# Semaphore allocation expressions tidied in all four phases of a fused tokenizer, linear attention, causal attention and mixture-of-experts kernel

A Trainium2 kernel in raw Bass, reviewed for correctness before it was run.

## The reference

~~~python
import numpy as np
import jax
import jax.numpy as jnp
def _softmax(x, axis=-1):
    return jax.nn.softmax(x, axis=axis)
def _gelu(x):
    return jax.nn.gelu(x, approximate=True)
def _silu(x):
    return jax.nn.silu(x)
def _sigmoid(x):
    return jax.nn.sigmoid(x)
def _layernorm(x, axis=-1, eps=1e-05):
    m = jnp.mean(x, axis=axis, keepdims=True)
    v = jnp.var(x, axis=axis, keepdims=True)
    return (x - m) / jnp.sqrt(v + eps)
def _scatter_add(tgt, idx, src, axis=0):
    return tgt.at[idx].add(src)
def _segment_sum(src, seg, n):
    return jax.ops.segment_sum(src, seg, n)
kernel_name = 'mk_vit_tower_d1_tok_img256_r4_b861c9'
def setup_inputs(seed: int=0):
    np.random.seed(seed)
    _w = jnp.asarray
    def _rec_inputs():
        import jax
        import jax.numpy as jnp
        _rk = jax.random.key(seed)
        x = -0.000125008 + 0.999885 * jax.random.normal(jax.random.fold_in(_rk, 1), (128, 64, 64, 64), jnp.float32)
        return x
    x = _rec_inputs()
    def _L0_tok_setup():
        import jax, jax.numpy as jnp
        import numpy as np
        B, C, H, W = (32, 64, 64, 64)
        STRIDE, HEADS = (4, 8)
        def _ln(x, w, b):
            mu = x.mean(-1, keepdims=True)
            var = ((x - mu) ** 2).mean(-1, keepdims=True)
            return (x - mu) * jax.lax.rsqrt(var + 1e-05) * w + b
        key = jax.random.key(seed)
        ks = jax.random.split(key, 4)
        return {'features': jax.random.normal(ks[0], (B, C, H, W), dtype=jnp.float32), 'ln_q_w': jnp.ones((C,), jnp.float32), 'ln_q_b': jnp.zeros((C,), jnp.float32), 'Wq': jax.random.normal(ks[1], (C, C), dtype=jnp.float32) * 0.02, 'ln_kv_w': jnp.ones((C,), jnp.float32), 'ln_kv_b': jnp.zeros((C,), jnp.float32), 'Wkv': jax.random.normal(ks[2], (2 * C, C), dtype=jnp.float32) * 0.02, 'proj_w': jax.random.normal(ks[3], (C, C), dtype=jnp.float32) * 0.02, 'proj_b': jnp.zeros((C,), jnp.float32), 'conv_stride': STRIDE, 'num_heads': HEADS}
    _L0_tok_all = _L0_tok_setup()
    _L0_tok_in = {k: v for k, v in _L0_tok_all.items() if k in ('ln_q_w', 'ln_q_b', 'Wq', 'ln_kv_w', 'ln_kv_b', 'Wkv', 'proj_w', 'proj_b')}
    del _L0_tok_all
    def _L0_attn_setup():
        import math
        import jax, jax.numpy as jnp
        import numpy as np
        EPS_DIV = 1e-07
        EPS_NORM = 1e-12
        def _l2_normalize(x, axis):
            n = jnp.sqrt(jnp.sum(x * x, axis=axis, keepdims=True))
            return x / jnp.maximum(n, EPS_NORM)
        key = jax.random.key(seed)
        ks = jax.random.split(key, 5)
        b, N, C = (8, 1024, 64)
        x = jax.random.normal(ks[0], (b, N, C), dtype=jnp.float32)
        W_qkv = jax.random.normal(ks[1], (C, 3 * C), dtype=jnp.float32) * (1.0 / math.sqrt(C))
        b_qkv = jax.random.normal(ks[2], (3 * C,), dtype=jnp.float32) * 0.02
        W_out = jax.random.normal(ks[3], (C, C), dtype=jnp.float32) * (1.0 / math.sqrt(C))
        b_out = jax.random.normal(ks[4], (C,), dtype=jnp.float32) * 0.02
        return {'x': x, 'W_qkv': W_qkv, 'b_qkv': b_qkv, 'W_out': W_out, 'b_out': b_out}
    _L0_attn_all = _L0_attn_setup()
    _L0_attn_in = {k: v for k, v in _L0_attn_all.items() if k in ('W_qkv', 'b_qkv', 'W_out', 'b_out')}
    del _L0_attn_all
    def _L0_ffn_setup():
        import jax, jax.numpy as jnp
        import numpy as np
        B, T, C = (64, 96, 64)
        NH, NKV = (4, 2)
        HD = C // NH
        NREP = NH // NKV
        NE, TOPK = (8, 2)
        HID = int(8 / 3 * C)
        EPS_RMS = 1e-06
        def _rope_tables(t_len):
            inv_freq = 1.0 / 10000.0 ** (np.arange(0, HD, 2, dtype=np.float32) / HD)
            t = np.arange(t_len, dtype=np.float32)
            freqs = np.outer(t, inv_freq)
            emb = np.concatenate([freqs, freqs], axis=-1)
            return (jnp.asarray(np.cos(emb)), jnp.asarray(np.sin(emb)))
        def _rotate_half(x):
            h = x.shape[-1] // 2
            return jnp.concatenate([-x[..., h:], x[..., :h]], axis=-1)
        def _rmsnorm(v, w):
            return v * jax.lax.rsqrt(jnp.mean(v * v, axis=-1, keepdims=True) + EPS_RMS) * w
        key = jax.random.key(seed)
        ks = jax.random.split(key, 10)
        s = lambda k, shape: jax.random.normal(k, shape, jnp.float32) * 0.02
        return {'x': jax.random.normal(ks[0], (B, T, C), jnp.float32), 'ln1_w': jnp.ones((C,), jnp.float32), 'ln2_w': jnp.ones((C,), jnp.float32), 'wq': s(ks[1], (NH * HD, C)), 'wk': s(ks[2], (NKV * HD, C)), 'wv': s(ks[3], (NKV * HD, C)), 'wo': s(ks[4], (C, C)), 'router_w': s(ks[5], (NE, C)), 'w1': s(ks[6], (NE, HID, C)), 'w2': s(ks[7], (NE, C, HID)), 'w3': s(ks[8], (NE, HID, C))}
    _L0_ffn_all = _L0_ffn_setup()
    _L0_ffn_in = {k: v for k, v in _L0_ffn_all.items() if k in ('ln1_w', 'ln2_w', 'wq', 'wk', 'wv', 'wo', 'router_w', 'w1', 'w2', 'w3')}
    del _L0_ffn_all
    return {'x': x, 'L0_tok_ln_q_w': _L0_tok_in['ln_q_w'], 'L0_tok_ln_q_b': _L0_tok_in['ln_q_b'], 'L0_tok_Wq': _L0_tok_in['Wq'], 'L0_tok_ln_kv_w': _L0_tok_in['ln_kv_w'], 'L0_tok_ln_kv_b': _L0_tok_in['ln_kv_b'], 'L0_tok_Wkv': _L0_tok_in['Wkv'], 'L0_tok_proj_w': _L0_tok_in['proj_w'], 'L0_tok_proj_b': _L0_tok_in['proj_b'], 'L0_attn_W_qkv': _L0_attn_in['W_qkv'], 'L0_attn_b_qkv': _L0_attn_in['b_qkv'], 'L0_attn_W_out': _L0_attn_in['W_out'], 'L0_attn_b_out': _L0_attn_in['b_out'], 'L0_ffn_ln1_w': _L0_ffn_in['ln1_w'], 'L0_ffn_ln2_w': _L0_ffn_in['ln2_w'], 'L0_ffn_wq': _L0_ffn_in['wq'], 'L0_ffn_wk': _L0_ffn_in['wk'], 'L0_ffn_wv': _L0_ffn_in['wv'], 'L0_ffn_wo': _L0_ffn_in['wo'], 'L0_ffn_router_w': _L0_ffn_in['router_w'], 'L0_ffn_w1': _L0_ffn_in['w1'], 'L0_ffn_w2': _L0_ffn_in['w2'], 'L0_ffn_w3': _L0_ffn_in['w3']}
def reference(x, L0_tok_ln_q_w, L0_tok_ln_q_b, L0_tok_Wq, L0_tok_ln_kv_w, L0_tok_ln_kv_b, L0_tok_Wkv, L0_tok_proj_w, L0_tok_proj_b, L0_attn_W_qkv, L0_attn_b_qkv, L0_attn_W_out, L0_attn_b_out, L0_ffn_ln1_w, L0_ffn_ln2_w, L0_ffn_wq, L0_ffn_wk, L0_ffn_wv, L0_ffn_wo, L0_ffn_router_w, L0_ffn_w1, L0_ffn_w2, L0_ffn_w3):
    import jax
    import jax.numpy as jnp
    def _L0_tok_ref(features, ln_q_w, ln_q_b, Wq, ln_kv_w, ln_kv_b, Wkv, proj_w, proj_b, conv_stride, num_heads):
        import jax, jax.numpy as jnp
        import numpy as np
        B, C, H, W = (32, 64, 64, 64)
        STRIDE, HEADS = (4, 8)
        def _ln(x, w, b):
            mu = x.mean(-1, keepdims=True)
            var = ((x - mu) ** 2).mean(-1, keepdims=True)
            return (x - mu) * jax.lax.rsqrt(var + 1e-05) * w + b
        s = conv_stride
        b, c, hh, ww = features.shape
        h, w = (hh // s, ww // s)
        hw, n, d = (h * w, s * s, c // num_heads)
        scale = c ** (-0.5)
        x = features.reshape(b, c, h, s, w, s)
        reduce_feats = x.mean((3, 5)).reshape(b, c, hw).transpose(0, 2, 1)
        unf = x.transpose(0, 1, 2, 4, 3, 5).reshape(b, c, hw, n).transpose(0, 2, 3, 1)
        q = _ln(reduce_feats, ln_q_w, ln_q_b) @ Wq.T
        q = q.reshape(b, hw, num_heads, d).transpose(0, 2, 1, 3)
        kv = _ln(unf, ln_kv_w, ln_kv_b) @ Wkv.T
        kv = kv.reshape(b, hw, n, 2, num_heads, d).transpose(3, 0, 4, 1, 2, 5)
        k, v = (kv[0], kv[1])
        attn = jax.nn.softmax(jnp.einsum('bhpd,bhpnd->bhpn', q * scale, k), axis=-1)
        aggre = jnp.einsum('bhpn,bhpnd->bhpd', attn, v)
        aggre = aggre.transpose(0, 2, 1, 3).reshape(b, hw, c)
        return reduce_feats + aggre @ proj_w.T + proj_b
    def _L0_attn_ref(x, W_qkv, b_qkv, W_out, b_out):
        import math
        import jax, jax.numpy as jnp
        import numpy as np
        EPS_DIV = 1e-07
        EPS_NORM = 1e-12
        def _l2_normalize(x, axis):
            n = jnp.sqrt(jnp.sum(x * x, axis=axis, keepdims=True))
            return x / jnp.maximum(n, EPS_NORM)
        b, N, C = x.shape
        qkv = x @ W_qkv + b_qkv
        q, k, v = jnp.split(qkv, 3, axis=2)
        q = q - jnp.mean(q, axis=2, keepdims=True)
        k = k - jnp.mean(k, axis=2, keepdims=True)
        q2 = q * q
        k2 = k * k
        q2s = jnp.sum(q2, axis=2, keepdims=True)
        k2s = jnp.sum(k2, axis=2, keepdims=True)
        k2 = _l2_normalize(k2 / (k2s + EPS_DIV), axis=-2)
        q2 = _l2_normalize(q2 / (q2s + EPS_DIV), axis=-1)
        kv = jnp.einsum('bnc,bnd->bcd', k2, v)
        t2 = jnp.einsum('bnc,bcd->bnd', q2, kv) / math.sqrt(N)
        attn = v + t2
        return attn @ W_out + b_out
    def _L0_ffn_ref(x, ln1_w, ln2_w, wq, wk, wv, wo, router_w, w1, w2, w3):
        import jax, jax.numpy as jnp
        import numpy as np
        B, T, C = (64, 96, 64)
        NH, NKV = (4, 2)
        HD = C // NH
        NREP = NH // NKV
        NE, TOPK = (8, 2)
        HID = int(8 / 3 * C)
        EPS_RMS = 1e-06
        def _rope_tables(t_len):
            inv_freq = 1.0 / 10000.0 ** (np.arange(0, HD, 2, dtype=np.float32) / HD)
            t = np.arange(t_len, dtype=np.float32)
            freqs = np.outer(t, inv_freq)
            emb = np.concatenate([freqs, freqs], axis=-1)
            return (jnp.asarray(np.cos(emb)), jnp.asarray(np.sin(emb)))
        def _rotate_half(x):
            h = x.shape[-1] // 2
            return jnp.concatenate([-x[..., h:], x[..., :h]], axis=-1)
        def _rmsnorm(v, w):
            return v * jax.lax.rsqrt(jnp.mean(v * v, axis=-1, keepdims=True) + EPS_RMS) * w
        Bx, Tx, Cx = x.shape
        h = _rmsnorm(x, ln1_w)
        q = (h @ wq.T).reshape(Bx, Tx, NH, HD).transpose(0, 2, 1, 3)
        k = (h @ wk.T).reshape(Bx, Tx, NKV, HD).transpose(0, 2, 1, 3)
        v = (h @ wv.T).reshape(Bx, Tx, NKV, HD).transpose(0, 2, 1, 3)
        cos, sin = _rope_tables(Tx)
        cos, sin = (cos[None, None], sin[None, None])
        q = q * cos + _rotate_half(q) * sin
        k = k * cos + _rotate_half(k) * sin
        k = jnp.repeat(k, NREP, axis=1)
        v = jnp.repeat(v, NREP, axis=1)
        scores = jnp.einsum('bhtd,bhsd->bhts', q, k) / jnp.sqrt(jnp.float32(HD))
        causal = jnp.tril(jnp.ones((Tx, Tx), dtype=bool))
        scores = jnp.where(causal[None, None], scores, jnp.float32(-1e+30))
        att = jax.nn.softmax(scores, axis=-1)
        y = jnp.einsum('bhts,bhsd->bhtd', att, v).transpose(0, 2, 1, 3).reshape(Bx, Tx, Cx)
        x = x + y @ wo.T
        flat = _rmsnorm(x, ln2_w).reshape(-1, Cx)
        probs = jax.nn.softmax(flat @ router_w.T, axis=-1)
        tp, ti = jax.lax.top_k(probs, TOPK)
        tp = tp / (jnp.sum(tp, axis=-1, keepdims=True) + 1e-09)
        weights = jnp.sum(tp[..., None] * jax.nn.one_hot(ti, NE, dtype=flat.dtype), axis=1)
        out = jnp.zeros_like(flat)
        for e in range(NE):
            hh = jax.nn.silu(flat @ w1[e].T) * (flat @ w3[e].T)
            out = out + weights[:, e:e + 1] * (hh @ w2[e].T)
        return x + out.reshape(Bx, Tx, Cx)
    h = _L0_tok_ref(x, L0_tok_ln_q_w, L0_tok_ln_q_b, L0_tok_Wq, L0_tok_ln_kv_w, L0_tok_ln_kv_b, L0_tok_Wkv, L0_tok_proj_w, L0_tok_proj_b, 4, 8)
    h = h + _L0_attn_ref(_layernorm(h, axis=-1), L0_attn_W_qkv, L0_attn_b_qkv, L0_attn_W_out, L0_attn_b_out)
    h = h + _L0_ffn_ref(_layernorm(h, axis=-1), L0_ffn_ln1_w, L0_ffn_ln2_w, L0_ffn_wq, L0_ffn_wk, L0_ffn_wv, L0_ffn_wo, L0_ffn_router_w, L0_ffn_w1, L0_ffn_w2, L0_ffn_w3)
    return h
_drawn_inputs = setup_inputs
def setup_inputs(seed=0):
    import zlib
    import numpy as np
    out = dict(_drawn_inputs(seed))
    spreads = {'L0_tok_ln_q_w': (1.0, 0.6),
     'L0_tok_ln_q_b': (0.0, 0.8),
     'L0_tok_ln_kv_w': (1.0, 0.6),
     'L0_tok_ln_kv_b': (0.0, 0.307),
     'L0_tok_proj_b': (0.0, 0.1),
     'L0_ffn_ln1_w': (1.0, 0.6),
     'L0_ffn_ln2_w': (1.0, 0.6)}
    factors = {'L0_tok_Wq': 8.0,
     'L0_attn_b_out': 4.676,
     'L0_ffn_wq': 8.0,
     'L0_ffn_wk': 8.0,
     'L0_ffn_wv': 6.884,
     'L0_ffn_wo': 4.413,
     'L0_ffn_router_w': 8.0,
     'L0_ffn_w1': 8.0,
     'L0_ffn_w2': 8.0,
     'L0_ffn_w3': 8.0}
    for name, (base, spread) in spreads.items():
        noise = np.random.default_rng([zlib.crc32(name.encode()), seed]).standard_normal(out[name].shape)
        drawn = base * np.exp(spread * noise) if base else spread * noise
        out[name] = jnp.asarray(drawn.astype(out[name].dtype))
    for name, factor in factors.items():
        out[name] = (out[name] * factor).astype(out[name].dtype)
    return out
~~~

## The kernel before

This version passed the check below.

Parts that the change does not touch are left out, as marked.

~~~python
from contextlib import ExitStack
import concourse.bass as bass
from concourse import mybir
F32 = mybir.dt.float32
F32R = mybir.dt.float32r
BF16 = mybir.dt.bfloat16
ALU = mybir.AluOpType
ACT = mybir.ActivationFunctionType
AX = mybir.AxisListType
IMAGES, CH, SIDE, PATCH, HEADS = 128, 64, 64, 4, 8
PAIRS = IMAGES // 2
PIX = SIDE * SIDE
NPATCH = PIX // PATCH ** 2
CHUNKS = PIX // 512
LN_EPS = 1e-5
def columns(*parts):
    at, out = 0, {}
    for name, width in parts:
        out[name] = at
        at += width
    out["end"] = at
    return out
A_W = columns(("wkv", 128), ("wv_swapped", 128), ("proj", 128), ("wq", 128), ("lnkv_w", 1), ("lnkv_b", 1),
              ("lnq_w", 1), ("lnq_b", 1), ("proj_b", 1))
A_C = columns(("centre", 128), ("mean", 128), ("mean0", 32), ("mean1", 32), ("head0", 32), ("head1", 32),
              ("spread", CHUNKS * 128))
GROUPS = PAIRS // 2
DIV_EPS, NORM_EPS = 1e-7, 1e-12
B_W = columns(("wqkv", 192), ("wv_t", 128), ("w_out", 64), ("bv_rep", 128), ("bias", 192), ("b_out", 64))
B_C = columns(("ident", 128), ("centre", 128), ("ones", 1))
RMS_EPS = 1e-6
C_W = columns(("w_in", 448), ("wo", 128), ("router", 16), ("ln1_w", 1), ("ln2_w", 1))
C_C = columns(("ident", 128), ("mask", 1024), ("rope_q", 256), ("rope_kc", 256), ("rope_ks", 256), ("lower", 64))
EXPERTS, HIDDEN = 8, int(8 / 3 * 64)
TAIL = HIDDEN - 128
PER_TAIL = 128 // TAIL
TAIL_EXPERTS = [list(range(e, min(e + PER_TAIL, EXPERTS))) for e in range(0, EXPERTS, PER_TAIL)]
UNITS = len(TAIL_EXPERTS) + EXPERTS
D_W = columns(("w1", UNITS * 128), ("w3", UNITS * 128), ("w2", 2 * EXPERTS * 64))
def new_semaphore(nc, held, name):
    held.append(nc.alloc_semaphore(name=name))
    return held[-1]
def tokenize_phase(nc, held, x, wpack, cpack, h1_out):
    with ExitStack() as ctx:
        def sb(name, shape, dt=F32):
            return ctx.enter_context(nc.sbuf_tensor(name, shape, dt))
        def sem(name):
            return (new_semaphore(nc, held, name))
        wsb = sb("a_wsb", [128, A_W["end"]])
        csb = sb("a_csb", [128, A_C["end"]])
        def w(name, width):
            return wsb[:, A_W[name]:A_W[name] + width]
        def c(name, width):
            return csb[:, A_C[name]:A_C[name] + width]
        kv_fold = sb("a_kv_fold", [128, 128])
        kv_w = sb("a_kv_w", [128, 128])
        spread_heads = sb("a_spread_heads", [128, CHUNKS * 128], F32R)
        v_bias = sb("a_v_bias", [128, 1])
        proj_bias = sb("a_proj_bias", [128, 1])
        lnq_w16 = sb("a_lnq_w16", [128, 1])
        eps = sb("a_eps", [128, 1])
        LNV = sb("a_lnv", [128, 512])
        LNQ = sb("a_lnq", [128, NPATCH])
        X = [sb(f"a_x{k}", [128, PIX]) for k in range(4)]
        XSQ = [sb(f"a_xsq{k}", [128, PIX]) for k in range(2)]
        T1 = sb("a_pool1", [128, PIX // 2])
        T2 = sb("a_pool2", [128, PIX // 4])
        T3 = sb("a_pool3", [128, PIX // 8])
        SUM = [sb(f"a_sum{k}", [128, NPATCH]) for k in range(4)]
        CEN = sb("a_cen", [128, NPATCH])
        CSQ = sb("a_csq", [128, NPATCH])
        SDQ = sb("a_sdq", [128, NPATCH])
        RSQ = sb("a_rsq", [128, NPATCH])
        XN = sb("a_xn", [128, NPATCH])
        XA = sb("a_xa", [128, NPATCH])
        Q = [sb(f"a_q{k}", [128, NPATCH]) for k in range(2)]
        PROD = sb("a_prod", [128, PIX])
        MSQ = sb("a_msq", [128, 512])
        VAR = sb("a_var", [128, 512])
        SDP = sb("a_sdp", [128, 512])
        RSTD = [sb(f"a_rstd{k}", [128, 512]) for k in range(2)]
        LG = sb("a_lg", [128, 512])
        MX = sb("a_mx", [128, 32])
        LS = sb("a_ls", [128, 512])
        EX = sb("a_ex", [128, 512])
        ZS = sb("a_zs", [128, 32])
        RZ = sb("a_rz", [128, 32])
        ER = sb("a_er", [128, 512])
        WT = sb("a_wt", [128, 512])
        WHI = sb("a_whi", [128, 512], F32R)
        WLO = sb("a_wlo", [128, 512], F32R)
        WBC = [sb(f"a_wbc{k}", [128, 512]) for k in range(2)]
        VW = [sb(f"a_vw{k}", [128, 512]) for k in range(2)]
        AG = [sb(f"a_ag{k}", [128, NPATCH]) for k in range(2)]
        PJ = sb("a_pj", [128, NPATCH])
        H1 = [sb(f"a_h1_{k}", [128, NPATCH]) for k in range(2)]
        def bank(name):
            return ctx.enter_context(nc.psum_tensor(name, [128, 512], F32))
        pK = [bank("a_pk0"), bank("a_pk1")]
        pV = [bank("a_pv0"), bank("a_pv1")]
        pB0, pMU, pEX, pM = (bank(n) for n in ("a_pb0", "a_pmu", "a_pex", "a_pm"))
        pB = [pB0, pEX]
        pL = pMU
        names = ("consts_loaded prep_dve prep_pe prep_act prep_pool k_ready v_ready wbc_ready prod_ready log_ready vw_ready "
                 "ag_ready wbc_copied stats_ready mean_ready varq_ready qproj_ready pj_mm xsq_ready sum_step "
                 "sum_ready er_ready cen_ready rsq_ready xn_ready csq_ready lnq_ready lnv_ready xa_ready q_ready msq_ready "
                 "var_ready sdp_ready rstd_ready logit_ready max_ready shift_ready exp_ready z_ready rz_ready "
                 "wt_ready whi_ready wlo_ready pj_ready h1_ready").split()
        S = {n: sem("a_" + n) for n in names}
        x_loaded = [sem(f"a_x_loaded{k}") for k in range(4)]
        h1_stored = [sem(f"a_h1_stored{k}") for k in range(2)]
        LAG = 2
        x_view = x.rearrange("(i m) c h w -> i (m c) (h w)", m=2)
# ... lines 114 to 477 left out
                        if g > LAG:
                            value_sums(t - 1, u + 3, g - LAG - 1)
                    if has(t + 1):
                        if g == 0:
                            q_centre(t + 1, (u + 1) % 4)
                        if g == 5:
                            q_norm(t + 1)
                if has(t - 1):
                    value_sums(t - 1, u + 3, CHUNKS - 1)
                if has(t):
                    softmax_logits(t, u)
                    softmax_weights(t)
                    weights_lo(t)
            run_steps(dve, step)
            h1_sum(PAIRS - 1, 3)
def linear_attention_phase(nc, held, h1, wpack, cpack, h2_out):
    with ExitStack() as ctx:
        def sb(name, shape, dt=F32):
            return ctx.enter_context(nc.sbuf_tensor("b_" + name, shape, dt))
        wsb = sb("wsb", [128, B_W["end"]])
        csb = sb("csb", [128, B_C["end"]])
        def w(name, width):
            return wsb[:, B_W[name]:B_W[name] + width]
        def c(name, width):
            return csb[:, B_C[name]:B_C[name] + width]
        w_raw = sb("w_raw", [128, 256])
        w_mid = sb("w_mid", [128, 256])
        w_mean = sb("w_mean", [128, 2])
        w_all = sb("w_all", [128, 256])
        bias = sb("bias", [128, 256])
        b_mean = sb("b_mean", [128, 2])
        w_out16 = sb("w_out16", [128, 64])
        eps = sb("eps", [128, 1])
        H = [sb(f"h{k}", [128, 512]) for k in range(4)]
        HT = [sb(f"ht{k}", [128, 512]) for k in range(2)]
        HSQ = sb("hsq", [128, 512])
        S1, S2, M2, V0, V1 = (sb(n, [128, 8]) for n in ("s1", "s2", "m2", "v0", "v1"))
        SD1 = sb("sd1", [128, 8])
        RSTD = sb("rstd", [128, 8])
        QKV = [sb(f"qkv{k}", [128, 4, 4, 128]) for k in range(4)]
        Q2 = sb("q2", [128, 512])
        K2 = sb("k2", [128, 512])
        SS, SE, F = (sb(n, [128, 16]) for n in ("ss", "se", "f"))
        Q2N = [sb(f"q2n{k}", [128, 512]) for k in range(2)]
        K2N = [sb(f"k2n{k}", [128, 512]) for k in range(2)]
        VOH = [sb(f"voh{k}", [128, 512]) for k in range(2)]
        Q2S = sb("q2s", [128, 512])
        K2S = [sb(f"k2s{k}", [128, 512]) for k in range(2)]
        NQ = sb("nq", [128, 8])
        NQM = [sb(f"nqm{k}", [128, 8]) for k in range(2)]
        SDQ, RQ = sb("sdq", [128, 8]), sb("rq", [128, 8])
        QT = sb("qt", [128, 512])
        KVD = sb("kvd", [128, 2, 128])
        NKM, SDK, RK = (sb(n, [128, 2]) for n in ("nkm", "sdk", "rk"))
        MX = sb("mx", [128, 2, 128])
        O1 = sb("o1", [128, 512])
        H2 = [sb(f"h2_{k}", [128, 512]) for k in range(2)]
        def bank(name):
            return ctx.enter_context(nc.psum_tensor("b_" + name, [128, 512], F32))
        pT, pQT, pKV, pOUT = (bank(n) for n in ("pt", "pqt", "pkv", "pout"))
        pQ = [bank(f"pq{k}") for k in range(4)]
        names = ("consts_loaded prep_pe prep_act prep_dve prep_pool ht_mm qkv_mm kv_mm qt_mm m_mm out_mm "
                 "ht_ready hsq_ready sums_ready m2_ready v0_ready v1_ready sd1_ready rstd_ready qkv_ready "
                 "sq_ready ss_ready se_ready f_ready scaled_ready voh_ready q2s_ready k2s_ready nq_ready nqm_ready "
                 "sdq_ready rq_ready qt_ready kvd_ready nkm_ready sdk_ready rk_ready mx_ready o1_ready h2_ready").split()
        S = {n: (new_semaphore(nc, held, "b_" + n)) for n in names}
        h_loaded = [(new_semaphore(nc, held, f"b_h_loaded{k}")) for k in range(4)]
        h2_stored = [(new_semaphore(nc, held, f"b_h2_stored{k}")) for k in range(2)]
        def wait(eng, name, value):
            if not isinstance(value, int) or value > 0:
                eng.wait_ge(S[name], value)
        def has(t):
            return not isinstance(t, int) or 0 <= t < GROUPS
        def run_steps(eng, step):
            for t in range(4):
                step(t, t)
            with eng.Fori(0, GROUPS // 4 - 2) as j:
                for u in range(4):
                    step(4 * j + (4 + u), u)
            for t in range(GROUPS - 4, GROUPS + 2):
                step(t, t % 4)
        def tiles(ap):
            return ap.rearrange("p (k c) -> p k c", c=64)
        def by_half(ap):
            return ap.rearrange("p (q c) -> p q c", c=128)
        def each(ap, n=64):
            return ap.unsqueeze(2).broadcast_to([128, ap.shape[1], n])
        h1_view = h1.rearrange("(s j) p f -> s p j f", j=2)
        block = ctx.enter_context(nc.Block())
        @block.sync
        def _(sp):
            sp.dma_start(wsb[:], wpack).then_inc(S["consts_loaded"], 16)
            sp.dma_start(csb[:], cpack).then_inc(S["consts_loaded"], 16)
            def load(t, u):
                wait(sp, "qkv_mm", 2 * (t - 3))
                sp.dma_start(H[u][:].rearrange("p (j f) -> p j f", j=2),
                             h1_view[bass.ds(t, 1)].rearrange("o p j f -> (o p) j f")).then_inc(h_loaded[u], 16)
            def store(t, u):
                sp.wait_ge(S["h2_ready"], t + 1)
                sp.dma_start(h2_out[bass.ds(t, 1)].rearrange("o p f -> (o p) f"), H2[u % 2][:]).then_inc(h2_stored[u % 2], 16)
            for t in range(3):
                load(t, t)
            def step(t, u):
                if has(t + 3):
                    load(t + 3, (u + 3) % 4)
                if has(t - 2):
                    store(t - 2, (u + 2) % 4)
            run_steps(sp, step)
            for k in range(2):
                sp.wait_ge(h2_stored[k], 16 * GROUPS // 2)
        @block.gpsimd
        def _(pool):
            nc.gpsimd.memset(eps[:], LN_EPS).then_inc(S["prep_pool"], 1)
            nc.gpsimd.memset(KVD[:], 0.0).then_inc(S["prep_pool"], 1)
            nc.gpsimd.memset(MX[:], 0.0).then_inc(S["prep_pool"], 1)
            def scale(t, u):
                pool.wait_ge(S["f_ready"], t + 1)
                wait(pool, "qt_mm", t - 1)
                nc.gpsimd.tensor_tensor(tiles(Q2N[u % 2][:]), tiles(Q2[:]), each(F[:, 0:8]), ALU.mult).then_inc(S["scaled_ready"], 1)
                nc.gpsimd.tensor_tensor(tiles(K2N[u % 2][:]), tiles(K2[:]), each(F[:, 8:16]), ALU.mult).then_inc(S["scaled_ready"], 1)
                wait(pool, "h2_ready", t - 1)
                nc.gpsimd.tensor_tensor(by_half(VOH[u % 2][:]), QKV[u][:, :, 3, :], by_half(HT[u % 2][:]), ALU.add).then_inc(S["voh_ready"], 1)
            def step(t, u):
                if has(t - 1):
                    scale(t - 1, (u + 3) % 4)
            run_steps(pool, step)
        @block.scalar
        def _(act):
            act.wait_ge(S["prep_pe"], 1)
            nc.scalar.activation(w_raw[:, 192:256], pQ[0][:, 0:64], ACT.Copy).then_inc(S["prep_act"], 1)
            nc.scalar.activation(w_raw[:, 0:192], w("wqkv", 192), ACT.Copy).then_inc(S["prep_act"], 1)
            act.wait_ge(S["prep_pe"], 2)
            nc.scalar.activation(w_mid[:], pQ[1][:, 0:256], ACT.Copy).then_inc(S["prep_act"], 1)
# ... lines 611 to 662 left out
        def _(pe):
# ... lines 664 to 671 left out
            def transpose_in(t, u):
                pe.wait_ge(h_loaded[u], 4 * (t - u) + 16)
                wait(pe, "ht_ready", t)
                wait(pe, "hsq_ready", t)
# ... lines 676 to 732 left out
        def _(dve):
# ... lines 734 to 816 left out
            def finish(t, u):
# ... lines 818 to 823 left out
                if not isinstance(t, int) or t >= 2:
                    dve.wait_ge(h2_stored[u % 2], 8 * (t - u % 2))
                nc.vector.tensor_tensor(H2[u % 2][:], O1[:], VOH[u % 2][:], ALU.add).then_inc(S["h2_ready"], 1)
            def step(t, u):
# ... lines 828 to 835 left out
                if has(t - 2):
                    fold_norms(t - 2)
                    finish(t - 2, u)
                if has(t - 1):
                    query_norms(t - 1, (u + 1) % 2)
            run_steps(dve, step)
def causal_attention_phase(nc, held, h2, wpack, cpack, res_out, flat_out, gates_out):
    with ExitStack() as ctx:
        def sb(name, shape, dt=F32):
            return ctx.enter_context(nc.sbuf_tensor("c_" + name, shape, dt))
        wsb = sb("wsb", [128, C_W["end"]])
        csb = sb("csb", [128, C_C["end"]])
        def w(name, width):
            return wsb[:, C_W[name]:C_W[name] + width]
        def c(name, width):
            return csb[:, C_C[name]:C_C[name] + width]
        w_in = sb("w_in", [128, 3 * 128 + 64])
        ident_b = sb("ident_b", [128, 128], BF16)
        mask_b = sb("mask_b", [128, 2, 512], BF16)
        eps_ln = sb("eps_ln", [128, 1])
        eps_rms = sb("eps_rms", [128, 1])
        H2 = [sb(f"h2_{k}", [128, 512]) for k in range(4)]
        HSQ = sb("hsq", [128, 512])
        S1, S2, M2, V0, V1, VE, RV, MU2, NM, RS, SDM, RR = (
            sb(n, [128, 8]) for n in ("s1", "s2", "m2", "v0", "v1", "ve", "rv", "mu2", "nm", "rs", "sdm", "rr"))
        U0 = sb("u0", [128, 512])
        U = [sb(f"u_{k}", [128, 512]) for k in range(4)]
        UR = [sb(f"ur{k}", [128, 512]) for k in range(2)]
        URT = sb("urt", [128, 512])
        VT = [sb(f"vt{k}", [128, 4, 64]) for k in range(2)]
        QC = [[sb(f"qc{k}_{i}", [128, 512]) for i in range(2)] for k in range(2)]
        KR = [[sb(f"kr{k}_{i}", [128, 512]) for i in range(2)] for k in range(2)]
        KC = sb("kc", [128, 512])
        KS = sb("ks", [128, 512])
        MX = [sb(f"mx{k}", [128, 4]) for k in range(3)]
        PR = [sb(f"pr{k}", [128, 512]) for k in range(2)]
        PTS = [sb(f"pts{k}", [128, 512]) for k in range(2)]
        SUM = [sb(f"sum{k}", [128, 32]) for k in range(2)]
        RSUM = sb("rsum", [128, 32])
        Y = sb("y", [128, 512])
        YT = sb("yt", [128, 512])
        X1 = sb("x1", [128, 512])
        XSQ = sb("xsq", [128, 512])
        S3, SDX, R2 = (sb(n, [128, 8]) for n in ("s3", "sdx", "r2"))
        XR = sb("xr", [128, 512])
        RES = [sb(f"res{k}", [128, 512]) for k in range(2)]
        FT = [sb(f"ft{k}", [128, 512]) for k in range(2)]
        RL, RLS, RE, RP, RK, SEL, W0 = (sb(n, [128, 64]) for n in ("rl", "rls", "re", "rp", "rk", "sel", "w0"))
        RMX, RZ, RRZ, WS, WSE, RWS = (sb(n, [128, 8]) for n in ("rmx", "rz", "rrz", "ws", "wse", "rws"))
        GT, EQ, EQM, BEFORE = (sb(n, [128, 512]) for n in ("gt", "eq", "eqm", "before"))
        G = [sb(f"g{k}", [128, 64]) for k in range(2)]
        def bank(name):
            return ctx.enter_context(nc.psum_tensor("c_" + name, [128, 512], F32))
        pS = [bank(f"ps{k}") for k in range(3)]
        pPT = [bank(f"ppt{k}") for k in range(2)]
        pY = bank("py")
        pA, pB = bank("pa"), bank("pb")
        names = ("consts_loaded prep_act prep_dve prep_pool "
                 "hsq_ready sums_ready m2_ready v0_ready v1_ready ve_ready rv_ready mu2_ready nm_ready rs_ready "
                 "sdm_ready rr_ready u0_ready u_ready ur_ready ut_mm urt_ready v_mm vt_ready q_mm qc_ready "
                 "k_mm kc_ready ks_ready kr_ready scores_ready max_ready exp_ready pt_mm pts_ready pv_mm rsum_ready "
                 "y_ready yt_mm yt_ready wo_mm x1_ready xsq_ready s3_ready sdx_ready r2_ready xr_ready res_ready "
                 "ft_mm ft_ready router_mm rl_ready rmx_ready rls_ready re_ready rz_ready rrz_ready rp_ready "
                 "gt_ready eq_ready eqm_ready before_ready rank_ready sel_ready w0_ready ws_ready wse_ready rws_ready "
                 "g_ready").split()
        S = {n: (new_semaphore(nc, held, "c_" + n)) for n in names}
        h_loaded = [(new_semaphore(nc, held, f"c_h_loaded{k}")) for k in range(4)]
        res_stored, flat_stored, gates_stored = (
            [(new_semaphore(nc, held, f"c_{n}_stored{k}")) for k in range(2)] for n in ("res", "flat", "gates"))
        def wait(eng, name, value):
            if not isinstance(value, int) or value > 0:
                eng.wait_ge(S[name], value)
        def has(t):
            return not isinstance(t, int) or 0 <= t < GROUPS
        def run_steps(eng, step):
            for t in range(-2, 4):
                step(t, t % 4)
            with eng.Fori(0, GROUPS // 4 - 2) as j:
                for u in range(4):
                    step(4 * j + (4 + u), u)
            for t in range(GROUPS - 4, GROUPS + 2):
                step(t, t % 4)
        def slot_wait(eng, sems, t, u):
            if not isinstance(t, int) or t >= 2:
                eng.wait_ge(sems[u % 2], 8 * (t - u % 2))
        def tiles(ap, n=64):
            return ap.rearrange("p (k c) -> p k c", c=n)
        def each(ap, n=64):
            return ap.unsqueeze(2).broadcast_to([128, ap.shape[1], n])
        block = ctx.enter_context(nc.Block())
        @block.sync
        def _(sp):
            sp.dma_start(wsb[:], wpack).then_inc(S["consts_loaded"], 16)
            sp.dma_start(csb[:], cpack).then_inc(S["consts_loaded"], 16)
            def load(t, u):
                wait(sp, "res_ready", t - 3)
                sp.dma_start(H2[u][:], h2[bass.ds(t, 1)].rearrange("o p f -> (o p) f")).then_inc(h_loaded[u], 16)
            def store(t, u):
                for name, buf, dst, sems in (("res_ready", RES, res_out, res_stored), ("ft_ready", FT, flat_out, flat_stored)):
                    sp.wait_ge(S[name], t + 1)
                    sp.dma_start(dst[bass.ds(t, 1)].rearrange("o p f -> (o p) f"), buf[u % 2][:]).then_inc(sems[u % 2], 16)
            def store_gates(t, u):
                sp.wait_ge(S["g_ready"], t + 1)
                sp.dma_start(gates_out[bass.ds(t, 1)].rearrange("o p f -> (o p) f"), G[u % 2][:]).then_inc(gates_stored[u % 2], 16)
            load(0, 0)
            def step(t, u):
                if has(t + 3):
                    load(t + 3, (u + 3) % 4)
                if has(t - 1):
                    store(t - 1, u + 3)
                if has(t - 2):
                    store_gates(t - 2, u + 2)
            run_steps(sp, step)
            for sems in (res_stored, flat_stored, gates_stored):
                for k in range(2):
                    sp.wait_ge(sems[k], 16 * GROUPS // 2)
        @block.gpsimd
        def _(pool):
            nc.gpsimd.memset(eps_ln[:], LN_EPS).then_inc(S["prep_pool"], 1)
            nc.gpsimd.memset(eps_rms[:], RMS_EPS).then_inc(S["prep_pool"], 1)
            def residual(t, u):
                pool.wait_ge(S["x1_ready"], t + 1)
                slot_wait(pool, res_stored, t, u)
                nc.gpsimd.tensor_tensor(RES[u % 2][:], H2[u][:], X1[:], ALU.add).then_inc(S["res_ready"], 1)
            def flat(t, u):
                pool.wait_ge(S["r2_ready"], t + 1)
                wait(pool, "ft_mm", t)
                nc.gpsimd.tensor_tensor(tiles(XR[:]), tiles(X1[:]), each(R2[:]), ALU.mult).then_inc(S["xr_ready"], 1)
            def centre(t, u):
                pool.wait_ge(h_loaded[u], 4 * (t - u) + 16)
                pool.wait_ge(S["nm_ready"], t + 1)
                wait(pool, "u_ready", t)
                nc.gpsimd.tensor_tensor(tiles(U0[:]), tiles(H2[u][:]), each(NM[:]), ALU.subtract).then_inc(S["u0_ready"], 1)
            def normalise(t, u):
# ... lines 970 to 983 left out
            def step(t, u):
                if has(t + 2):
                    centre(t + 2, (u + 2) % 4)
                if has(t - 1):
                    residual(t - 1, (u + 3) % 4)
                    flat(t - 1, u)
                if has(t + 2):
                    normalise(t + 2, (u + 2) % 4)
# ... lines 992 to 999 left out
        def _(act):
# ... lines 1001 to 1004 left out
            def squares(t, u):
                act.wait_ge(h_loaded[u], 4 * (t - u) + 16)
                wait(act, "sums_ready", 2 * t)
                nc.scalar.activation(HSQ[:], H2[u][:], ACT.Square).then_inc(S["hsq_ready"], 1)
# ... lines 1009 to 1220 left out
        def _(dve):
# ... lines 1222 to 1225 left out
            def statistics(t, u):
                dve.wait_ge(h_loaded[u], 4 * (t - u) + 16)
                wait(dve, "v0_ready", t)
                wait(dve, "nm_ready", t)
# ... lines 1230 to 1383 left out
                        if n == 4:
                            rotate_query(t + 1, u + 1, 0)
                        if n == 5:
                            rotate_query(t + 1, u + 1, 1)
                        if n == 6:
                            key_cos(t + 1, 0)
                        if n == 7:
                            key_sin(t + 1, 0)
                        if n == 9:
                            key_cos(t + 1, 1)
                        if n == 10:
                            key_sin(t + 1, 1)
                    if has(t - 1):
                        if n == 2:
                            add_attention(t - 1, (u + 3) % 4)
                        if n == 4:
                            x_sums(t - 1)
                        if n == 6:
                            x_factor(t - 1)
                        if n == 11:
                            router_logits(t - 1)
                    if has(t - 2):
                        if n == 0:
                            router_shift(t - 2)
                        if n == 3:
                            router_probs(t - 2)
                        if n == 5:
                            router_greater(t - 2)
                        if n == 8:
                            router_equal(t - 2)
                        if n == 9:
                            router_rank(t - 2)
                        if n == 10:
                            router_select(t - 2)
                        if n == 12:
                            router_gates(t - 2, u)
                if has(t):
                    normalise_values(t, u)
            run_steps(dve, step)
def experts_phase(nc, held, flat, gates, res, wpack, out):
    STEPS = 2 * GROUPS
    with ExitStack() as ctx:
        def sb(name, shape, dt=F32):
            return ctx.enter_context(nc.sbuf_tensor("d_" + name, shape, dt))
        wsb = sb("wsb", [128, D_W["end"]])
        w_high = sb("w_high", [128, 2, UNITS * 128], F32R)
        w_low = sb("w_low", [128, 2, UNITS * 128], F32R)
        F2 = [sb(f"f2_{k}", [128, 512]) for k in range(4)]
        HL = [sb(f"hl{k}", [128, 512], F32R) for k in range(2)]
        SG = [sb(f"sg{k}", [128, 512]) for k in range(2)]
        HH = [sb(f"hh{k}", [128, 512]) for k in range(4)]
        GB = [sb(f"g{k}", [128, 64]) for k in range(2)]
        RB = [sb(f"r{k}", [128, 512]) for k in range(2)]
        GY = [sb(f"gy{k}", [128, 4, 512]) for k in range(2)]
        Y4 = sb("y4", [128, 4, 256])
        Y2 = sb("y2", [128, 4, 128])
        Y1 = sb("y1", [128, 4, 64])
        OUT = [sb(f"out{k}", [128, 512]) for k in range(2)]
        def bank(name):
            return ctx.enter_context(nc.psum_tensor("d_" + name, [128, 512], F32))
        pH1 = [bank(f"ph1_{k}") for k in range(2)]
        pH3 = [bank(f"ph3_{k}") for k in range(2)]
        pY = [bank(f"py{k}") for k in range(4)]
        names = ("weights_loaded w_high_ready w_low_ready high_ready low_ready hidden_mm silu_ready hh_ready w2_mm "
                 "gated_ready y4_ready y2_ready y1_ready out_ready").split()
        S = {n: (new_semaphore(nc, held, "d_" + n)) for n in names}
        f_loaded = [(new_semaphore(nc, held, f"d_f_loaded{k}")) for k in range(4)]
        g_loaded, r_loaded, out_stored = (
            [(new_semaphore(nc, held, f"d_{n}{k}")) for k in range(2)] for n in ("g_loaded", "r_loaded", "out_stored"))
        def wait(eng, name, value):
            if not isinstance(value, int) or value > 0:
                eng.wait_ge(S[name], value)
        def has(t):
            return not isinstance(t, int) or 0 <= t < STEPS
        def run_steps(eng, step):
            for t in range(-1, 4):
                step(t, t % 4)
            with eng.Fori(0, STEPS // 4 - 2) as j:
                for u in range(4):
                    step(4 * j + (4 + u), u)
            for t in range(STEPS - 4, STEPS + 1):
                step(t, t % 4)
        block = ctx.enter_context(nc.Block())
        @block.sync
        def _(sp):
            sp.dma_start(wsb[:], wpack).then_inc(S["weights_loaded"], 16)
            def load(s, v):
                wait(sp, "low_ready", 2 * s - 2)
                for i in range(2):
                    rows = flat[bass.ds(s, 1), 64 * i:64 * i + 64].rearrange("o p f -> (o p) f")
                    for half in range(2):
                        sp.dma_start(F2[2 * v + i][64 * half:64 * half + 64, :], rows).then_inc(f_loaded[2 * v + i], 16)
                wait(sp, "gated_ready", 8 * (s - 1))
                sp.dma_start(GB[v][:], gates[bass.ds(s, 1)].rearrange("o p f -> (o p) f")).then_inc(g_loaded[v], 16)
                wait(sp, "out_ready", 2 * (s - 1))
                sp.dma_start(RB[v][:], res[bass.ds(s, 1)].rearrange("o p f -> (o p) f")).then_inc(r_loaded[v], 16)
            def store(s, v):
                sp.wait_ge(S["out_ready"], 2 * s + 2)
                dst = out[bass.ds(s, 1)].rearrange("o q p c -> p (o q) c")
                sp.dma_start(dst, OUT[v][:].rearrange("p (q c) -> p q c", c=64)).then_inc(out_stored[v], 16)
            load(0, 0)
            load(1, 1)
            store(0, 0)
            with sp.Fori(0, GROUPS // 2 - 1) as j:
                for v in range(2):
                    load(2 * j + (2 + v), v)
                    store(2 * j + (1 + v), (1 + v) % 2)
            store(GROUPS - 1, 1)
            for v in range(2):
                sp.wait_ge(out_stored[v], 16 * GROUPS // 2)
        @block.gpsimd
        def _(pool):
            def fold(t, u):
                i, v = u % 2, u // 2
                gy = GY[i]
                pool.wait_ge(S["gated_ready"], 4 * t + 4)
                wait(pool, "y2_ready", t)
                nc.gpsimd.tensor_tensor(Y4[:], gy[:, :, 0:256], gy[:, :, 256:512], ALU.add).then_inc(S["y4_ready"], 1)
                pool.wait_ge(S["y4_ready"], t + 1)
                wait(pool, "y1_ready", t)
                nc.gpsimd.tensor_tensor(Y2[:], Y4[:, :, 0:128], Y4[:, :, 128:256], ALU.add).then_inc(S["y2_ready"], 1)
                pool.wait_ge(S["y2_ready"], t + 1)
                wait(pool, "out_ready", t)
                nc.gpsimd.tensor_tensor(Y1[:], Y2[:, :, 0:64], Y2[:, :, 64:128], ALU.add).then_inc(S["y1_ready"], 1)
                pool.wait_ge(S["y1_ready"], t + 1)
                pool.wait_ge(r_loaded[v], 4 * (t - u) + 16)
                if i == 0 and (not isinstance(t, int) or t >= 4):
                    pool.wait_ge(out_stored[v], 4 * (t - u))
                r = RB[v][:].rearrange("p (a h i c) -> p a h i c", a=2, h=2, i=2)[:, :, :, i]
                o = OUT[v][:].rearrange("p (a i h c) -> p a i h c", a=2, i=2, h=2)[:, :, i]
                y = Y1[:].rearrange("p (a h) c -> p a h c", a=2)
                nc.gpsimd.tensor_tensor(o, r, y, ALU.add).then_inc(S["out_ready"], 1)
            def step(t, u):
                if has(t - 1):
# ... lines 1518 to 1520 left out
        def _(act):
# ... lines 1522 to 1524 left out
            def high(t, u):
                act.wait_ge(f_loaded[u], 8 * (t - u) + 32)
                wait(act, "hidden_mm", UNITS * (t - 1))
                nc.scalar.activation(HL[u % 2][:], F2[u][:], ACT.Copy).then_inc(S["high_ready"], 1)
# ... lines 1529 to 1579 left out
        def _(dve):
# ... lines 1581 to 1593 left out
            def gated(t, u, m):
                v, i = u // 2, u % 2
                if m == 0:
                    dve.wait_ge(g_loaded[v], 4 * (t - u) + 16)
                    dve.wait_ge(S["w2_mm"], UNITS * t + UNITS)
                    wait(dve, "y4_ready", t - 1)
# ... lines 1600 to 1670 left out
def consts_c(np):
# ... lines 1672 to 1680 left out
    rope_q = np.tile(np.concatenate([cos, sin], 0) * np.float32(0.25), (4, 1))
    lower = (np.arange(8)[None] < np.arange(8)[:, None]).astype(np.float32).reshape(1, 64)
    return np.ascontiguousarray(np.concatenate(
        [np.eye(128, dtype=np.float32)] + mask + [rope_q, np.tile(cos, (8, 1)), np.tile(sin, (8, 1)), np.tile(lower, (128, 1))],
        1).astype(np.float32))
def pack_d(inputs, np):
# ... lines 1687 to 1700 left out
    return np.ascontiguousarray(np.concatenate([units(w1), units(w3), down.reshape(128, -1)], 1))
def end_phase(nc, held):
    nc.all_engine_barrier()
    nc.clear_and_free_semaphores(held)
    held.clear()
    nc.all_engine_barrier()
def build(nc, ap, out):
    def scratch(name, shape):
        return nc.dram_tensor(name, shape, F32).ap()
    tokens = scratch("tokens", [PAIRS, 128, NPATCH])
    mixed = scratch("mixed", [GROUPS, 128, 512])
    residual = scratch("residual", [GROUPS, 128, 512])
    flat = scratch("flat", [GROUPS, 128, 512])
    gates = scratch("gates", [GROUPS, 128, 8 * EXPERTS])
    held = []
    tokenize_phase(nc, held, ap["x"], ap["wa"], ap["ca"], tokens)
    end_phase(nc, held)
    linear_attention_phase(nc, held, tokens, ap["wb"], ap["cb"], mixed)
    end_phase(nc, held)
    causal_attention_phase(nc, held, mixed, ap["wc"], ap["cc"], residual, flat, gates)
    end_phase(nc, held)
    experts_phase(nc, held, flat, gates, residual, ap["wd"], out)
def kernel(**inputs):
    import numpy as np
# ... lines 1725 to 1730 left out
    ap = {n: nc.dram_tensor(f"in_{n}", a.shape, mybir.dt.from_np(a.dtype), kind="ExternalInput").ap() for n, a in arrays.items()}
    out = nc.dram_tensor("out_0_dram", (IMAGES, NPATCH, CH), F32, kind="ExternalOutput").ap()
# ... lines 1733 to 1736 left out
~~~

## The change

The kernel runs four phases in raw Bass with hand-placed semaphores, and each phase allocates its semaphores through `new_semaphore`, which records them in `held` so that `end_phase` can clear and free them. The change rewrites those allocation sites in a plainer form, without the extra brackets around each call. Names, list sizes, order of allocation and every instruction are meant to stay as they were.

~~~diff
--- before.py
+++ after.py
@@ -44,9 +44,9 @@
     with ExitStack() as ctx:
         def sb(name, shape, dt=F32):
             return ctx.enter_context(nc.sbuf_tensor(name, shape, dt))
         def sem(name):
-            return (new_semaphore(nc, held, name))
+            return new_semaphore(nc, held, name)
         wsb = sb("a_wsb", [128, A_W["end"]])
         csb = sb("a_csb", [128, A_C["end"]])
         def w(name, width):
             return wsb[:, A_W[name]:A_W[name] + width]
@@ -539,11 +539,11 @@
         names = ("consts_loaded prep_pe prep_act prep_dve prep_pool ht_mm qkv_mm kv_mm qt_mm m_mm out_mm "
                  "ht_ready hsq_ready sums_ready m2_ready v0_ready v1_ready sd1_ready rstd_ready qkv_ready "
                  "sq_ready ss_ready se_ready f_ready scaled_ready voh_ready q2s_ready k2s_ready nq_ready nqm_ready "
                  "sdq_ready rq_ready qt_ready kvd_ready nkm_ready sdk_ready rk_ready mx_ready o1_ready h2_ready").split()
-        S = {n: (new_semaphore(nc, held, "b_" + n)) for n in names}
-        h_loaded = [(new_semaphore(nc, held, f"b_h_loaded{k}")) for k in range(4)]
-        h2_stored = [(new_semaphore(nc, held, f"b_h2_stored{k}")) for k in range(2)]
+        S = {n: new_semaphore(nc, held, "b_" + n) for n in names}
+        h_loaded = [new_semaphore(nc, held, f"b_h_loaded{k}") for k in range(4)]
+        h2_stored = [new_semaphore(nc, held, f"b_h2_stored{k}") for k in range(2)]
         def wait(eng, name, value):
             if not isinstance(value, int) or value > 0:
                 eng.wait_ge(S[name], value)
         def has(t):
@@ -897,12 +897,12 @@
                  "y_ready yt_mm yt_ready wo_mm x1_ready xsq_ready s3_ready sdx_ready r2_ready xr_ready res_ready "
                  "ft_mm ft_ready router_mm rl_ready rmx_ready rls_ready re_ready rz_ready rrz_ready rp_ready "
                  "gt_ready eq_ready eqm_ready before_ready rank_ready sel_ready w0_ready ws_ready wse_ready rws_ready "
                  "g_ready").split()
-        S = {n: (new_semaphore(nc, held, "c_" + n)) for n in names}
-        h_loaded = [(new_semaphore(nc, held, f"c_h_loaded{k}")) for k in range(4)]
+        S = {n: new_semaphore(nc, held, "c_" + n) for n in names}
+        h_loaded = [new_semaphore(nc, held, f"c_h_loaded{k}") for k in range(4)]
         res_stored, flat_stored, gates_stored = (
-            [(new_semaphore(nc, held, f"c_{n}_stored{k}")) for k in range(2)] for n in ("res", "flat", "gates"))
+            [new_semaphore(nc, held, f"c_{n}_stored{k}") for k in range(2)] for n in ("res", "flat", "gates"))
         def wait(eng, name, value):
             if not isinstance(value, int) or value > 0:
                 eng.wait_ge(S[name], value)
         def has(t):
@@ -1445,12 +1445,12 @@
         pH3 = [bank(f"ph3_{k}") for k in range(2)]
         pY = [bank(f"py{k}") for k in range(4)]
         names = ("weights_loaded w_high_ready w_low_ready high_ready low_ready hidden_mm silu_ready hh_ready w2_mm "
                  "gated_ready y4_ready y2_ready y1_ready out_ready").split()
-        S = {n: (new_semaphore(nc, held, "d_" + n)) for n in names}
-        f_loaded = [(new_semaphore(nc, held, f"d_f_loaded{k}")) for k in range(4)]
+        S = {n: new_semaphore(nc, held, "d_" + n) for n in names}
+        f_loaded = [new_semaphore(nc, held, f"d_f_loaded{k}") for k in range(4)]
         g_loaded, r_loaded, out_stored = (
-            [(new_semaphore(nc, held, f"d_{n}{k}")) for k in range(2)] for n in ("g_loaded", "r_loaded", "out_stored"))
+            [new_semaphore(nc, held, f"d_{n}{k}") for k in range(2)] for n in ("g_loaded", "r_loaded", "out_stored"))
         def wait(eng, name, value):
             if not isinstance(value, int) or value > 0:
                 eng.wait_ge(S[name], value)
         def has(t):
~~~

## The check

The check is the build for the chip, then a run in the instruction-level simulator with its race detector on. The run must end, and the outputs must be finite and agree with the reference within bounds. The ways it can end:

A. it passes
B. a data race: two accesses to the same memory (SBUF, PSUM or DRAM) that nothing orders, a PSUM bank conflict among them
C. a semaphore race: a wait that different increments can meet, or an increment or clear that is not ordered with a wait and can change what the wait sees
D. deadlock or hang: instructions wait on each other for ever, whether the build finds the cycle, the simulator stops, or the run times out
E. NaN or inf turns up in an output or on the way
F. wrong values: finite, but they differ from the reference by more than the check allows
G. a read of memory that was never written or still holds another tile's data, or an access out of bounds
H. the build refuses the kernel: no space, an operand or instruction that the hardware rules do not allow, or a check of the builder such as low-precision accumulation
I. the chip stops the program with an error

## The review, before the run

The diff touches only Python expressions that allocate semaphores. The earlier version passed, so the question is whether any allocated object, its name or its order differs, and whether the edited text still parses.

**Tuple or value.** `(new_semaphore(nc, held, name))` has no comma inside the outer brackets. It is a grouped expression, not a one-element tuple, so dropping the brackets returns the same handle. `sem` in the tokenizer phase therefore still returns a semaphore.

**Comprehensions.** In `S = {n: new_semaphore(nc, held, "b_" + n) for n in names}` the value expression ends at `for`. The sum `"b_" + n` stays inside the call, so precedence cannot change. The same holds for the `c_` and `d_` forms.

**Nested generators.** `[new_semaphore(nc, held, f"c_{n}_stored{k}") for k in range(2)] for n in ("res", "flat", "gates"))` still closes the bracket opened on the previous line. It yields three lists of two, unpacked into `res_stored, flat_stored, gates_stored`. The `d_{n}{k}` form balances in the same way and unpacks into `g_loaded, r_loaded, out_stored`. The inner list is built while `n` has its current value, so the names stay distinct.

**Names and sizes.** `b_h_loaded{k}`, `c_h_loaded{k}` and `d_f_loaded{k}` keep `range(4)`. The store lists and the `g_loaded` and `r_loaded` lists keep `range(2)`. No prefix is dropped, so no two handles in a phase collide.

**Capacity and release.** Counting names and lists gives 45+6 = 51 semaphores in the tokenizer phase, 40+6 = 46 in linear attention, 68+10 = 78 in causal attention and 14+10 = 24 in the experts. The sum, 199, is below the 256 hardware semaphores the Trainium skill's overview page gives per NeuronCore, even with no reuse. Each call still runs `held.append(...)`, so `nc.clear_and_free_semaphores(held)` between two barriers sees the same list.

**Counts against waits, sampled.**
- Linear attention: slot `u` of `H` receives +16 per load, and the reader waits `4 * (t - u) + 16`. For t = u + 4m that is 16m + 16, the full count of load m.
- `h2_stored[k]` ends at `16 * GROUPS // 2` = 256, which is 16 stores of 16 with GROUPS = 32. The reuse wait `8 * (t - u % 2)` is 16 at t = 2, exactly the first store of that slot.
- Experts: two half loads give +32 per use of `F2[u]`, and `high` waits `8 * (t - u) + 32`, so 32 and then 64.
- The expert sync loop `Fori(0, GROUPS // 2 - 1)` runs 15 trips. With its prologue and epilogue that is loads 0 to 31 and stores 0 to 31, so each `out_stored` reaches 256.

**Data hazards.** No buffer, PSUM bank, engine instruction, `wait_ge` or `then_inc` appears in a changed line of the diff. The order of `S[...]` then the lists is kept, so even the semaphore numbers handed out should match. `fold` keeps its same-engine waits on `y4_ready`, `y2_ready` and `y1_ready` between dependent GpSimd adds, and `VOH` reuse keeps its wait on `h2_ready`.

**Shapes, dtypes, space, initialisation, numerics.** All are untouched: the `F32R` splits, the `memset` of `KVD` and `MX`, the eps tiles and the weight packs remain as they were.

**Least trusted place.** The two nested generator assignments are the lines where lost brackets could most easily change parsing. Counting brackets closes that doubt. The omitted regions are stated to be untouched, and they use these handles only through `S` and the lists, whose shapes are unchanged.

Chances: A 98%, B 0.4%, C 0.4%, D 0.3%, E 0.1%, F 0.3%, G 0.1%, H 0.3%, I 0.1%.

Forecast: A

## The result

The version passed the check.

## Which parts matter

Each of these was run through the same check:

- the change without its part at lines 543 to 545 (from `S = {n: (new_semaphore(nc, held, "b_" + n)) for n in names}`) of the kernel before: passed the check
- the change without its part at lines 901 to 904 (from `S = {n: (new_semaphore(nc, held, "c_" + n)) for n in names}`) of the kernel before: passed the check
- the change without its part at lines 1449 to 1452 (from `S = {n: (new_semaphore(nc, held, "d_" + n)) for n in names}`) of the kernel before: passed the check

## Why

**What the change can reach.** Every changed line in the diff respells a Python expression that allocates semaphores. No instruction, `wait_ge`, `then_inc`, buffer, bank or DMA appears in a changed line. If each expression yields the same handles under the same names in the same order, the program built is the same one that passed before.

**Brackets around one call.** `(new_semaphore(nc, held, name))` has no comma inside the outer brackets, so it is grouping and not a tuple. `return new_semaphore(nc, held, name)` returns the same handle. A trailing comma is the small slip here: `S[n]` would then hold a one-element tuple, and calls such as `eng.wait_ge(S[name], value)` would receive it. That form was not run.

**Dictionary comprehensions.** In `S = {n: new_semaphore(nc, held, "b_" + n) for n in names}` the string sum is still an argument of the call. Had the closing bracket moved to before `+ n`, the name would be constant and the sum would apply to a handle. That was not run either.

**Nested lists.** The inner form `[new_semaphore(nc, held, f"c_{n}_stored{k}") for k in range(2)]` keeps its square brackets. It is therefore built eagerly while the outer `n` holds its current value. `gates_stored` and the others stay lists of two that `sems[k]` and `sems[u % 2]` can index. Round brackets in place of the square ones would leave generators, which cannot be indexed; with no brackets there at all, the two `for` clauses would merge into one flat generator that does not unpack into three lists. Neither form was run.

**Release between phases.** `held.append(nc.alloc_semaphore(name=name))` and `return held[-1]` are untouched. `nc.clear_and_free_semaphores(held)` therefore frees the same list, between two `nc.all_engine_barrier()` calls. By the printed lists the phases allocate 51, 46, 78 and 24 semaphores, before the change and after it.

**Counts that rely on the list sizes.** These lines are unchanged, but they depend on the lists keeping their lengths.
- With `GROUPS` = 32, each `h2_stored[k]` receives 16 stores of 16, which meets `16 * GROUPS // 2` = 256.
- `H[u]` is one of four slots with one semaphore each. For t = u + 4m the wait `4 * (t - u) + 16` is 16m + 16, the full count of that slot's load.
- In the experts phase, slot `F2[u]` gains 32 per use from its two half loads, and the wait `8 * (t - u) + 32` asks for 32, then 64.

A `range(4)` cut to `range(2)` would have left `h_loaded[u]` without entries for u of 2 and 3. The diff cuts none.

**What the runs decide.** The whole change passed. It also passed with any one of three parts left out: the `b_` lines, the `c_` lines and the `d_` lines. So old and new spellings mix freely across these phases, as they must if they mean the same thing. The `sem` helper of the tokenizer phase was not left out in a run of its own. It rests on the reading above and on the pass of the whole.

**What is not settled.** No run compares the built programs, so the claim that they are identical follows from Python's rules and not from a printed comparison. The regions left out of the listing are stated to be untouched by the change, so their own correctness rests on the pass of the version before.

## On a chip

The edit alters no instruction, so it adds nothing that only a chip could show; this rests on the code. For the kernel as a whole, the Trainium skill's "ScalarE: Activation LUTs" page says activations come from fitted tables with per-function error budgets, and nothing shown says whether the simulator reproduces those errors, so agreement with the reference on a chip is open.

## The review in hindsight

The forecast was right. The deciding step was "It is a grouped expression, not a one-element tuple, so dropping the brackets returns the same handle", followed by the check that the nested forms keep their square brackets and their sizes. The semaphore counts of 51, 46, 78 and 24 agree with the printed name lists.

One argument is looser than it reads. The comparison of 199 with 256 takes every hardware semaphore as available to the kernel, while the index on the Trainium skill's "Trainium Kernel Development and Optimization" page also mentions reserved semaphores, whose number is not shown. The stronger argument needs no limit: the number allocated and the release through `held` are the same as in the version that passed.

The sampled waits sit on unchanged lines. They show what the list lengths must support, but they did not decide the forecast.

## What to carry to other kernels

When a change only respells allocation expressions, check at least these: a comma that makes a tuple, square brackets turned into the round ones of a lazy generator, the range that sets a list's length, the name string, the other arguments, and the order of calls. The pass of the version before speaks for the unchanged waits and increments as far as the handles are shown to be the same. Leaving out one part at a time, as was done here for three phases, is a cheap way to test whether two spellings are interchangeable.
